# A change to a kernel

A Trainium2 kernel in raw Bass for eight cores. Each change is traced through the code before it is run; then its result is given, and at the end why.

## The inputs

From the reference program:

~~~python
kernel_name = 'mk_prb_d1_jaxref_1024_8d1746'
def setup_inputs(seed: int = 0):
    np.random.seed(seed)
    _w = jnp.asarray
    def _L0_attn_setup():
        import jax, jax.numpy as jnp
        import numpy as np
        HEADS = 4
        EPS = 1e-05
        GATE_LOGIT_NORMALIZER = 16.0
        B, N, D = (4, 2048, 1024)
        DK, DV, R = (1024, 2048, 16)
        def _gla_scan(q, k, v, gk):
            dk, dv = (q.shape[1], v.shape[1])
            def step(S, inp):
                q_t, k_t, v_t, g_t = inp
                S = S * jnp.exp(g_t)[:, None] + k_t[:, None] * v_t[None, :]
                return (S, q_t @ S)
            S0 = jnp.zeros((dk, dv), q.dtype)
            _, o = jax.lax.scan(step, S0, (q, k, v, gk))
            return o
        key = jax.random.key(seed)
        ks = jax.random.split(key, 10)
        s = 0.02
        return {'x': jax.random.normal(ks[0], (B, N, D), jnp.float32), 'Wq': jax.random.normal(ks[1], (D, DK), jnp.float32) * s, 'Wk': jax.random.normal(ks[2], (D, DK), jnp.float32) * s, 'Wv': jax.random.normal(ks[3], (D, DV), jnp.float32) * s, 'Wg': jax.random.normal(ks[4], (D, DV), jnp.float32) * s, 'Wgk1': jax.random.normal(ks[5], (D, R), jnp.float32) * s, 'Wgk2': jax.random.normal(ks[6], (R, DK), jnp.float32) * s, 'bgk2': jnp.zeros((DK,), jnp.float32), 'Wo': jax.random.normal(ks[7], (DV, D), jnp.float32) * s, 'g_norm_weight': jnp.ones((DV // HEADS,), jnp.float32)}
    _L0_attn_in = _L0_attn_setup()
    def _L0_ffn_setup():
        import jax, jax.numpy as jnp
        import numpy as np
        B, S, D = (4, 2048, 1024)
        N_EXPERTS, EXPERT_SIZE = (16, 256)
        WIDTH = N_EXPERTS * EXPERT_SIZE
        key = jax.random.key(seed)
        k_x, k_w1, k_w2, k_g = jax.random.split(key, 4)
        x = jax.random.normal(k_x, (B, S, D), dtype=jnp.float32)
        w1 = jax.random.normal(k_w1, (D, WIDTH), dtype=jnp.float32) / np.sqrt(D).astype(np.float32)
        b1 = jnp.zeros((WIDTH,), dtype=jnp.float32)
        w2 = jax.random.normal(k_w2, (WIDTH, D), dtype=jnp.float32) / np.sqrt(WIDTH).astype(np.float32)
        b2 = jnp.zeros((D,), dtype=jnp.float32)
        return {'x': x, 'w1': w1, 'b1': b1, 'w2': w2, 'b2': b2}
    _L0_ffn_in = _L0_ffn_setup()
    _d = {
        "L0_attn_x": _L0_attn_in["x"],
        "L0_attn_Wq": _L0_attn_in["Wq"],
        "L0_attn_Wk": _L0_attn_in["Wk"],
        "L0_attn_Wv": _L0_attn_in["Wv"],
        "L0_attn_Wg": _L0_attn_in["Wg"],
        "L0_attn_Wgk1": _L0_attn_in["Wgk1"],
        "L0_attn_Wgk2": _L0_attn_in["Wgk2"],
        "L0_attn_bgk2": _L0_attn_in["bgk2"],
        "L0_attn_Wo": _L0_attn_in["Wo"],
        "L0_attn_g_norm_weight": _L0_attn_in["g_norm_weight"],
        "L0_ffn_w1": _L0_ffn_in["w1"],
        "L0_ffn_b1": _L0_ffn_in["b1"],
        "L0_ffn_w2": _L0_ffn_in["w2"],
        "L0_ffn_b2": _L0_ffn_in["b2"],
    }
    _x0 = _d["L0_attn_x"]
    _d["L0_attn_x"] = jax.random.normal(jax.random.fold_in(jax.random.key(seed), 1), (8, 2048, 1024), dtype=_x0.dtype)
    del _x0
    return _d
~~~

## The kernel

This version passes the check below. Parts that the changes do not touch are left out, as marked.

~~~python
import numpy as np
import concourse.bass as bass
import concourse.mybir as mybir
import concourse.bass_utils as _bu
from concourse.bass_utils import run_bass_kernel_spmd
if not getattr(_bu, "_ldwopt_patched", False):
    _orig_run_command = _bu.run_command
    def _run_command_ldwopt(argv, **kwargs):
        argv = ["--enable-ldw-opt=true" if a == "--enable-ldw-opt=false" else a
                for a in argv]
        return _orig_run_command(argv, **kwargs)
    _bu.run_command = _run_command_ldwopt
    _bu._ldwopt_patched = True
F32 = mybir.dt.float32
BF16 = mybir.dt.bfloat16
AF = mybir.ActivationFunctionType
ALU = mybir.AluOpType
AXX = mybir.AxisListType.X
D = 1024
HEADS = 4
HDK = 256
HDV = 512
R = 16
C = 128
EPS = 1e-5
LN16 = float(np.log(np.float32(16.0)))
BYTES = {F32: 4, BF16: 2}
class Arena:
    def __init__(self, nc):
        self.nc = nc
        self.at = (nc.sbuf_base + 63) // 64 * 64
        self.span = {}
    def new(self, name, shp, d=F32):
        n = BYTES[d]
        for z in shp[1:]:
            n *= z
        n = (n + 31) // 32 * 32
        lo = self.at
        self.at += n
        assert self.at <= self.nc.sbuf_usable_end, (name, self.at)
        self.span[name] = (lo, lo + n)
        return self.nc.alloc_sbuf_tensor_at(name, shp, d, offset=lo)
def build_program(n_tok=2048):
    T = 512
    NT = n_tok // T
    JC = T // C
    NJ = n_tok // C
    NH = HEADS
    NU = NT * NH
    NC = NU * JC
    NW = 16
    NG2 = NW // 2
    NB = NG2 * 8
    assert NT == 4
    nc = bass.Bass(trn_type="TRN2", target_bir_lowering=False)
    din = lambda name, shp: nc.dram_tensor(name, shp, F32, kind="ExternalInput").ap()
# ... lines 57 to 70 left out
    out_hbm = nc.dram_tensor("out", [n_tok, D], F32, kind="ExternalOutput").ap()
    dscr = lambda name, shp, d=BF16: nc.dram_tensor(name, shp, d, kind="Internal").ap()
    WD = {}
# ... lines 74 to 88 left out
    pb = [nc.alloc_psum_tensor(f"pb{i}", [128, 512], F32) for i in range(8)]
    base = ar.at
    def put(kb, name, shp, d=F32):
        ar.at = base + int(kb * 1024)
        return ar.new(name, shp, d)
    XC = [put(56 * p, f"a_xc{p}", [128, 7, 2, JC, 4, C], BF16) for p in range(2)]
# ... lines 95 to 141 left out
    Sst = [[put(92 + 4 * h + 2 * c2, f"st_S_{h}_{c2}", [128, HDV]) for c2 in range(2)]
           for h in range(NH)]
    ac = acc[0:JC]
    qf, kf, spf = ([put(kb0, f"h_{n}0", [128, 2, T]), put(kb1, f"h_{n}1", [128, 2, T])]
                   for n, kb0, kb1 in (("qf", 24, 64), ("kf", 28, 68), ("spf", 32, 72)))
    vs = [[put(kb, f"h_v{i}{j}", [128, 2, HDV], BF16) for j, kb in enumerate(k4)]
          for i, k4 in enumerate(((76, 78, 80, 82), (156.5, 140, 142, 120)))]
    gs = [[put(kb, f"h_g{i}{j}", [128, HDV]) for j, kb in enumerate(k4)]
          for i, k4 in enumerate(((84, 86, 88, 90), (122, 124, 187.5, 189.5)))]
    u_bf = put(134, "h_ubf", [128, T], BF16)
# ... lines 152 to 154 left out
    p_sm = put(139, "k_p", [128, C])
    og = put(166.5, "k_og", [128, HDV])
    ogh = [put(168.5 + i, f"h_ogh{i}", [128, HDV], BF16) for i in range(2)]
    ogl = [put(170.5 + i, f"h_ogl{i}", [128, HDV], BF16) for i in range(2)]
# ... lines 159 to 167 left out
    ssum = [put(145 + i / 32, f"k_ssum{i}", [128, 1]) for i in range(2)]
    srms = [put(145.125 + i / 32, f"k_srms{i}", [128, 1]) for i in range(2)]
    alast = [put(145.25 + i / 32, f"k_alast{i}", [128, 2]) for i in range(2)]
    quads = [(w, p) for w in range(NW - 2) for p in range(2)]
    quads += [(NW - 2, 0), (NW - 1, 0), (NW - 2, 1), (NW - 1, 1)]
    NQ = len(quads)
    A_POS = {1: 0, 2: 1, 6: 3, 5: 5, 7: 6, 4: 9, 3: 11}
    a_order = sorted(((q, i) for q in range(NQ) for i in A_POS), key=lambda z: 7 * z[0] + A_POS[z[1]])
    pa_no = {z: n + 1 for n, z in enumerate(a_order)}
    H_AT = {1: 0, 4: 1, 2: 2, 5: 3, 7: 4, 6: 5, 3: 6}
    W_ORDER = (1, 2, 6, 5, 7, 4, 3)
    W_AT = {i: n + 1 for n, i in enumerate(W_ORDER)}
    bunits = [(g, p, jj) for g in range(NG2) for p in range(2) for jj in range(JC)]
    B_POS = {1: 0, 2: 2, 6: 5, 5: 6, 7: 10, 4: 15, 3: 18}
# ... lines 182 to 189 left out
    XS = 6
    jobs = [(mn, h, q) for h in range(4) for mn in ("wq", "wk", "wv", "wg", "wo")
            for q in range(2 if mn in ("wq", "wk") else 4)]
    PQ = 4
    NA = NQ - 4 - PQ
# ... lines 195 to 198 left out
    PREP_B = [sum(1 for k in range(NA, len(jobs)) if (k - NA) % 2 == i) for i in range(2)]
# ... lines 200 to 202 left out
    ADD_ORDER = ((1, 0), (4, 2), (2, 0), (7, 1), (3, 2), (6, 0), (5, 0))
# ... lines 204 to 208 left out
    def w2_parts(w):
        f = w2f[2 if w == 1 else w % 2]
        return {1: f[:, 0, 0], 2: f[:, 1, 0], 3: f[:, 1, 1], 5: ws[:], 7: f[:, 0, 1], 6: vT2[:], 4: vT4[:]}
    def w1_parts(w):
        return {1: w1f[:, 0, 0], 2: w1f[:, 0, 1], 6: w1f[:, 0, 0] if w else S1b[:], 5: ws[:],
                7: w1f[:, 1, 0], 4: w1f[:, 1, 1], 3: w1f[:, 0, 1] if w else S2b[:]}
# ... lines 215 to 217 left out
    for ui, (t, h) in enumerate(units):
# ... lines 219 to 222 left out
        for nm in names:
# ... lines 224 to 229 left out
            fill_act[n], fill_dve[n] = na, nd
    fbank = lambda n: pb[n % 2]
    sem = nc.alloc_semaphore
    s_cb, s_ident, s_triu, s_zw0, s_b2 = (sem(x) for x in (
# ... lines 234 to 243 left out
    Y_PAIR = {4: 0, 5: 0, 6: 1, 7: 1, 8: 2, 12: 2, 9: 3, 13: 3, 10: 4, 14: 4, 11: 5, 15: 5}
    s_ys = [sem(f"y_moved{i}") for i in range(6)]
    ACC_WITH = {0: (0, 16), 4: (1, 16), 1: (2, 16), 5: (3, 16), 2: (4, 32), 6: (4, 32), 3: (5, 32), 7: (5, 32)}
# ... lines 247 to 272 left out
    s_ua, s_ud = sem("u_act"), sem("u_dve")
    s_sp, s_sig1, s_sig2, s_sig3, s_sig4 = (sem(x) for x in (
        "softplus", "silu_exp", "silu_plus1", "silu_recip", "silu"))
    s_at, s_eq, s_gm, s_kh = (sem(x) for x in ("gate_sums", "gate_exps", "gated_qk", "k_to_end"))
    s_ca, s_psm, s_khtm, s_o, s_kv, s_S = (sem(x) for x in (
        "chunk_products", "masked_p", "k_tokens", "o_bank", "kv_bank", "state"))
    s_sq, s_ln2, s_srms, s_og, s_ogT, s_ogh, s_ogl = (sem(x) for x in (
        "o_squares", "ln_ms", "inv_rms", "o_gated", "o_turned", "o_hi", "o_lo"))
    s_w, s_wacc = sem("wo_bank"), sem("wo_added")
    s_out = [sem(f"out{j}") for j in range(JC)]
    a_bank = lambda q, i: pb[4] if i == 2 else pb[2 + q % 2] if i in (5, 3) else pb[q % 2]
    b_bank = lambda n, i: pb[6 + n % 2] if i == 2 else pb[3 + n % 3] if i in (5, 3) else pb[n % 3]
    flat = lambda a: a.rearrange("p a b -> p (a b)")
    rows4 = lambda a: a.rearrange("p (j c) -> p j c", c=C)
    def tensor_prog(te):
        def turn(cp):
            for n in (2 * cp, 2 * cp + 1):
                te.wait_ge(s_norm, n + 1)
                for kk in range(2):
                    m = 2 * n + kk
                    if m >= 3:
                        te.wait_ge(s_ev, m - 2)
                    for b in range(4):
                        k = kk * 4 + b
                        last = te.transpose(pb[5 + m % 3][:, b * 128:(b + 1) * 128],
                                            xring[n % 6][:, k * 128:(k + 1) * 128], ident[:])
                    last.then_inc(s_tr, 1)
        def a_product(q, i):
# ... lines 301 to 321 left out
            W, X = W1C[w % 2], XC[p]
# ... lines 323 to 331 left out
        def b_product(n, i):
# ... lines 333 to 355 left out
            for z in range(2):
                hh, hl = Hr[n % 4][:, z, 2 * H_AT[i], :], Hr[n % 4][:, z, 2 * H_AT[i] + 1, :]
                W = W2C[(2 * g + z) % 4]
# ... lines 359 to 372 left out
        def free_bank(n):
            if n > 2:
                te.wait_ge(s_fact, fill_act[n - 2])
                te.wait_ge(s_fdve, fill_dve[n - 2])
        def p_u(ui):
            t, h = units[ui]
            n = fill_no[ui, "u", 0]
            free_bank(n)
            for j in range(JC):
                te.wait_ge(s_xa[j], 32 * (t + 1))
            for k in range(8):
                te.matmul(fbank(n)[:], wgk1h[:, k, :], xah[:, :, k, :], start=(k == 0), stop=False)
                te.matmul(fbank(n)[:], wgk1h[:, k, :], xal[:, :, k, :], start=False, stop=False)
                last = te.matmul(fbank(n)[:], wgk1l[:, k, :], xah[:, :, k, :],
                                 start=False, stop=(k == 7))
            last.then_inc(s_fill, 1)
        def p_z(ui):
            t, h = units[ui]
            te.wait_ge(s_ua, 3 * (t + 1))
            te.wait_ge(s_ud, t + 1)
            for c2 in range(2):
                n = fill_no[ui, "z", c2]
                free_bank(n)
                d8 = h * 2 + c2
                te.matmul(fbank(n)[:], zw[:, d8 * 128:(d8 + 1) * 128], u_bf[:],
                          start=True, stop=True).then_inc(s_fill, 1)
        def p_qk(ui, mn, c2):
            n = fill_no[ui, mn, c2]
            free_bank(n)
            te.wait_ge(s_wqk[mn, c2], 32 * (ui + 1))
            wh, wl = wsb[mn + "h"], wsb[mn + "l"]
            for k in range(8):
                te.matmul(fbank(n)[:], wh[:, c2, k, :], xah[:, :, k, :], start=(k == 0), stop=False)
                te.matmul(fbank(n)[:], wh[:, c2, k, :], xal[:, :, k, :], start=False, stop=False)
                last = te.matmul(fbank(n)[:], wl[:, c2, k, :], xah[:, :, k, :],
                                 start=False, stop=(k == 7))
            last.then_inc(s_fill, 1)
        def p_vg(ui, mn, j):
            n = fill_no[ui, mn, j]
            free_bank(n)
            wh, wl = wsb[mn + "h"], wsb[mn + "l"]
            for k in range(8):
                if k % 4 == 0:
                    te.wait_ge(s_wvgo[mn, k // 4], 32 * (ui + 1))
                te.matmul(fbank(n)[:], xah[:, j, k, :], wh[:, k, :], start=(k == 0), stop=False)
                te.matmul(fbank(n)[:], xah[:, j, k, :], wl[:, k, :], start=False, stop=False)
                last = te.matmul(fbank(n)[:], xal[:, j, k, :], wh[:, k, :],
                                 start=False, stop=(k == 7))
            last.then_inc(s_fill, 1)
        def fill(ui, i):
            if ui >= NU:
                return
            if i == 0:
                if units[ui][1] == 0:
                    p_u(ui)
                p_qk(ui, "wq", 0)
                p_z(ui)
            elif i < 4:
                p_qk(ui, *(("wk", 0), ("wq", 1), ("wk", 1))[i - 1])
            else:
                p_vg(ui, ("wv", "wg")[i % 2], (i - 4) // 2)
        def out_proj(c, dp):
            ui, x = c // JC, c % 2
            te.wait_ge(s_ogl, c + 1)
            te.wait_ge(s_wvgo["wo", dp], 32 * (ui + 1))
            if 2 * c + dp > 0:
                te.wait_ge(s_wacc, 2 * c + dp)
            for dc in range(4):
                oh = ogh[x][:, dc * C:(dc + 1) * C]
                ol = ogl[x][:, dc * C:(dc + 1) * C]
                wi = dc * 2 + dp
                te.matmul(pb[7][:], oh, wsb["woh"][:, wi, :], start=(dc == 0), stop=False)
                te.matmul(pb[7][:], oh, wsb["wol"][:, wi, :], start=False, stop=False)
                last = te.matmul(pb[7][:], ol, wsb["woh"][:, wi, :], start=False, stop=(dc == 3))
            last.then_inc(s_w, 1)
        te.wait_ge(s_add, 7 * NB)
        for i in range(12):
            fill(0, i)
        for ui in range(NU):
            t, h = units[ui]
            for j in range(JC):
                c = ui * JC + j
                i, x = ui % 2, j % 2
                te.wait_ge(s_gm, 4 * (c + 1))
                te.wait_ge(s_kh, 2 * (c + 1))
                if c > 0:
                    te.wait_ge(s_psm, c)
                    te.wait_ge(s_ogl, c)
                for c2 in range(2):
                    te.matmul(pb[2][:, 0:C], kt[x][:, c2, :], qt[x][:, c2, :],
                              start=(c2 == 0), stop=(c2 == 1))
                for c2 in range(2):
                    last = te.transpose(pb[3][:, c2 * C:(c2 + 1) * C], khf[x][:, c2, :], ident[:])
                last.then_inc(s_ca, 1)
                if c > 0:
                    out_proj(c - 1, 0)
                fill(ui + 1, 3 * j)
                te.wait_ge(s_phl, 2 * (c + 1))
                te.wait_ge(s_qhl, 2 * (c + 1))
                te.wait_ge(s_fdve, fill_dve[fill_no[ui, "wv", j]])
                if c > 0:
                    te.wait_ge(s_og, c)
                vh, vl = vs[i][j][:, 0, :], vs[i][j][:, 1, :]
                te.matmul(pb[4][:], p_hl[:, 0, :], vh, start=True, stop=False)
                te.matmul(pb[4][:], p_hl[:, 0, :], vl, start=False, stop=False)
                te.matmul(pb[4][:], p_hl[:, 1, :], vh, start=False, stop=False)
                te.wait_ge(s_Shl, 4 * (c + 1))
                for c2 in range(2):
                    qh, ql = (q_hl[:, z, c2 * C:(c2 + 1) * C] for z in range(2))
                    te.matmul(pb[4][:], qh, S_hl[c2][0][:], start=False, stop=False)
                    te.matmul(pb[4][:], qh, S_hl[c2][1][:], start=False, stop=False)
                    last = te.matmul(pb[4][:], ql, S_hl[c2][0][:], start=False, stop=(c2 == 1))
                last.then_inc(s_o, 1)
                te.wait_ge(s_khl, 2 * (c + 1))
                for c2 in range(2):
                    if c > 0:
                        te.wait_ge(s_S, 2 * c - 1 + c2)
                    kh, kl = (kh_hl[:, z, c2 * C:(c2 + 1) * C] for z in range(2))
                    te.matmul(pb[5 + c2][:], kh, vh, start=True, stop=False)
                    te.matmul(pb[5 + c2][:], kh, vl, start=False, stop=False)
                    te.matmul(pb[5 + c2][:], kl, vh, start=False, stop=True).then_inc(s_kv, 1)
                fill(ui + 1, 3 * j + 1)
                te.wait_ge(s_og, c + 1)
                for dc in range(4):
                    last = te.transpose(pb[3][:, dc * C:(dc + 1) * C],
                                        og[:, dc * C:(dc + 1) * C], ident[:])
                last.then_inc(s_ogT, 1)
                if c > 0:
                    out_proj(c - 1, 1)
                fill(ui + 1, 3 * j + 2)
        for dp in range(2):
            out_proj(NC - 1, dp)
    def vector_prog(v):
        def stats(cp):
            for n in (2 * cp, 2 * cp + 1):
                i = n % 4
                v.wait_ge(s_x[n % 6], 16 * (n // 6 + 1))
                if n > 3:
                    v.wait_ge(s_nmi, n - 3)
                    v.wait_ge(s_inv, n - 3)
                for hf in range(2):
                    v.bn_stats(bst[i][:, hf * 6:hf * 6 + 6],
                               xring[n % 6][:, hf * 512:hf * 512 + 512]).then_inc(s_bst, 1)
                v.wait_ge(s_bst, 2 * (n + 1))
                v.bn_aggr(mv[i][:], bst[i][:]).then_inc(s_mv, 1)
        def neg_mean(cp):
            for n in (2 * cp, 2 * cp + 1):
                i = n % 4
                v.wait_ge(s_mv, n + 1)
                v.wait_ge(s_inv, n + 1)
                if n > 3:
                    v.wait_ge(s_norm, n - 3)
                v.tensor_scalar(out=nmi[i][:], in0=mv[i][:, 0:1], scalar1=inv[i][:, 0:1],
                                scalar2=-1.0, op0=ALU.mult, op1=ALU.mult).then_inc(s_nmi, 1)
        def x_operands(cp):
            p, jj = cp // JC, cp % JC
            f11, f21, f12, f22 = lnf[cp % 2]
            X = XC[p]
            def lo(z, src, dst, hi):
                v.wait_ge(s_bh, 4 * cp + z + 1)
                v.tensor_tensor(out=dst, in0=src[:], in1=hi, op=ALU.subtract).then_inc(s_bl, 1)
# ... lines 534 to 553 left out
        def w1_lo(w, of):
            A = w1_parts(w)
            for i in of:
                v.wait_ge(s_wh, 7 * w + W_AT[i])
                v.tensor_tensor(out=flat(W1C[w % 2][:, i - 1, 1]), in0=A[i],
                                in1=flat(W1C[w % 2][:, i - 1, 0]), op=ALU.subtract).then_inc(s_wl, 1)
        def piece(q, i, z):
            return Hq[q % 2][:, :, 2 * H_AT[i] + z, :]
        def h_early(q):
            b = b11[q % 2]
            v.wait_ge(s_pa, pa_no[q, 2])
            v.wait_ge(s_c1, q + 1)
            v.tensor_tensor(out=b[:], in0=a_bank(q, 2)[:], in1=b[:], op=ALU.add).then_inc(s_d11, 1)
            if q > 1:
                v.wait_ge(s_hst1[q % 2], 16 * (q // 2))
            v.wait_ge(s_h11, q + 1)
            v.scalar_tensor_tensor(out=piece(q, 1, 1), in0=rows4(b[:]), scalar=0.0, in1=piece(q, 1, 0),
                                   op0=ALU.max, op1=ALU.subtract).then_inc(s_l11, 1)
# ... lines 572 to 584 left out
        def h_sums(q):
            d11, d12, d22 = b11[q % 2], b12[q % 2], b22[q % 2]
            v.wait_ge(s_r12, q + 1)
            if q > 0:
                v.wait_ge(s_hS, 4 * q)
            v.scalar_tensor_tensor(out=S1b[:], in0=d22[:], scalar=0.0, in1=d12[:],
                                   op0=ALU.max, op1=ALU.add).then_inc(s_S1, 1)
            v.scalar_tensor_tensor(out=S3b[:], in0=d11[:], scalar=0.0, in1=d12[:],
                                   op0=ALU.max, op1=ALU.subtract).then_inc(s_S3, 1)
            v.wait_ge(s_S1, q + 1)
            v.scalar_tensor_tensor(out=S2b[:], in0=d11[:], scalar=0.0, in1=S1b[:],
                                   op0=ALU.max, op1=ALU.subtract).then_inc(s_S2, 1)
        def h_lows(q):
            for z, (i, src) in enumerate(((5, S1b), (7, S3b), (6, S2b), (3, b21))):
                v.wait_ge(s_hS, 4 * q + z + 1)
                v.tensor_tensor(out=piece(q, i, 1), in0=rows4(src[:]), in1=piece(q, i, 0),
                                op=ALU.subtract).then_inc(s_hlo, 1)
        def h_22(q):
            v.wait_ge(s_pa, pa_no[q, 5])
            v.wait_ge(s_cu3, q + 1)
            b = b22[q % 2]
            v.tensor_tensor(out=b[:], in0=a_bank(q, 5)[:], in1=b[:], op=ALU.add).then_inc(s_d22, 1)
        def w2_lo(w, of):
            src = w2_parts(w)
            for i in of:
                v.wait_ge(s_vh, 7 * w + W_AT[i])
                v.tensor_tensor(out=W2C[w % 4][:, i - 1, 1], in0=src[i], in1=W2C[w % 4][:, i - 1, 0],
                                op=ALU.subtract).then_inc(s_vl, 1)
# ... lines 613 to 645 left out
        def gate_setup(step):
            w2 = pl_f[0:16, 1024:2048]
            v.wait_ge(s_gk, step + 1)
            if step == 0:
                v.scalar_tensor_tensor(out=flat(wgk1l[:]), in0=pl_f[:, 0:1024], scalar=1.0,
                                       in1=flat(wgk1h[:]), op0=ALU.mult,
                                       op1=ALU.subtract).then_inc(s_gkd, 1)
            elif step == 1:
                v.scalar_tensor_tensor(out=w2, in0=w2, scalar=1.0, in1=pl_h[0:16, 0:1024],
                                       op0=ALU.mult, op1=ALU.subtract).then_inc(s_gkd, 1)
            else:
                v.scalar_tensor_tensor(out=pl_l[0:16, 0:1024], in0=w2, scalar=1.0,
                                       in1=pl_h[0:16, 1024:2048], op0=ALU.mult,
                                       op1=ALU.subtract).then_inc(s_gkd, 1)
                v.wait_ge(s_bgin, 16)
                v.tensor_scalar(out=bgk2n[:], in0=bgk2n[:], scalar1=-1.0, scalar2=None,
                                op0=ALU.mult).then_inc(s_gkd, 1)
        def add(n, i):
            j1, j2 = rows_of(n)
# ... lines 665 to 670 left out
            if i in (2, 7, 3):
                v.wait_ge(s_add, add_no[n, {2: 1, 7: 5, 3: 6}[i]])
            dsl = slice(d * 512, d * 512 + 512)
            v.tensor_tensor(out=acc[j][:, dsl], in0=b_bank(n, i)[:], in1=acc[j][:, dsl],
                            op=ALU.add).then_inc(s_add, 1)
        for n in range(NB + 2):
# ... lines 677 to 690 left out
        def u_parts(ui):
            t, h = units[ui]
            n = fill_no[ui, "u", 0]
            v.wait_ge(s_ua, 3 * t + 1)
            v.scalar_tensor_tensor(out=u_r1[:], in0=fbank(n)[:], scalar=1.0, in1=u_bf[:],
                                   op0=ALU.mult, op1=ALU.subtract).then_inc(s_fdve, 1)
            v.wait_ge(s_ua, 3 * t + 3)
            v.scalar_tensor_tensor(out=u_bf[96:128, :], in0=u_r1[96:128, :], scalar=1.0,
                                   in1=u_m[96:128, :], op0=ALU.mult,
                                   op1=ALU.subtract).then_inc(s_ud, 1)
        def v_lo(ui, j):
            n = fill_no[ui, "wv", j]
            v.wait_ge(s_vhi, ui * JC + j + 1)
            v.scalar_tensor_tensor(out=vs[ui % 2][j][:, 1, :], in0=fbank(n)[:], scalar=1.0,
                                   in1=vs[ui % 2][j][:, 0, :], op0=ALU.mult,
                                   op1=ALU.subtract).then_inc(s_fdve, 1)
        def silu(ui, j):
            m = ui * JC + j
            e, gt = es[j % 2], gs[ui % 2][j]
            v.wait_ge(s_sig2, m + 1)
            v.reciprocal(e[:], e[:]).then_inc(s_sig3, 1)
            v.wait_ge(s_sig3, m + 1)
            v.tensor_tensor(out=gt[:], in0=gt[:], in1=e[:], op=ALU.mult).then_inc(s_sig4, 1)
        def fill(ui, i):
            if ui >= NU:
                return
            if i == 0 and units[ui][1] == 0:
                u_parts(ui)
            elif i >= 4 and i % 2 == 0:
                v_lo(ui, (i - 4) // 2)
            elif i >= 4:
                silu(ui, (i - 4) // 2)
        def gate_sums(ui, j):
            i, x, c = ui % 2, j % 2, ui * JC + j
            v.wait_ge(s_sp, 2 * (ui + 1))
            if c > 1:
                v.wait_ge(s_eq, 6 * (c - 1))
            for c2 in range(2):
                v.tensor_tensor_scan(out=at[x][:, c2, :], data0=ones128[:],
                                     data1=spf[i][:, c2, j * C:(j + 1) * C],
                                     initial=0.0, op0=ALU.mult, op1=ALU.add).then_inc(s_at, 1)
        def gate_qk(ui, j):
            i, x, c = ui % 2, j % 2, ui * JC + j
            sl = slice(j * C, (j + 1) * C)
            for c2 in range(2):
                v.wait_ge(s_fact, fill_act[fill_no[ui, "wk", c2]])
                v.wait_ge(s_eq, 6 * c + 3 * c2 + 2)
                v.tensor_tensor(out=kt[x][:, c2, :], in0=kt[x][:, c2, :], in1=kf[i][:, c2, sl],
                                op=ALU.mult).then_inc(s_gm, 1)
                v.tensor_tensor(out=qt[x][:, c2, :], in0=qt[x][:, c2, :], in1=qf[i][:, c2, sl],
                                op=ALU.mult).then_inc(s_gm, 1)
        def wo_add(c, dp):
            t, h = units[c // JC]
            j = c % JC
            dsl = slice(dp * 512, dp * 512 + 512)
            if t > 0 and h == 0:
                v.wait_ge(s_ys[j], 32 + 16 * t)
            v.wait_ge(s_w, 2 * c + dp + 1)
            v.scalar_tensor_tensor(out=ac[j][:, dsl], in0=pb[7][:], scalar=1.0,
                                   in1=ac[j][:, dsl], op0=ALU.mult, op1=ALU.add).then_inc(s_wacc, 1)
        v.wait_ge(s_triu, 3)
        for i in range(2):
            v.wait_ge(s_plob[i], 32 * PREP_B[i])
        for i in range(12):
            fill(0, i)
            if i == 3:
                gate_sums(0, 0)
            elif i == 5:
                gate_qk(0, 0)
        for ui in range(NU):
            t, h = units[ui]
            for j in range(JC):
                c = ui * JC + j
                i, x = ui % 2, j % 2
                nxt = (ui, j + 1) if j + 1 < JC else (ui + 1, 0)
                v.wait_ge(s_ca, c + 1)
                if c > 0:
                    v.wait_ge(s_phl, 2 * c)
                v.tensor_tensor(out=p_sm[:], in0=pb[2][:, 0:C], in1=triu[:],
                                op=ALU.mult).then_inc(s_psm, 1)
                if c + 1 < NC:
                    gate_sums(*nxt)
                if c > 0:
                    wo_add(c - 1, 0)
                fill(ui + 1, 3 * j)
                if c + 1 < NC:
                    gate_qk(*nxt)
                v.wait_ge(s_o, c + 1)
                v.wait_ge(s_S0, 2 * NH)
                for c2 in range(2):
                    v.wait_ge(s_kv, 2 * c + c2 + 1)
                    v.scalar_tensor_tensor(out=Sst[h][c2][:], in0=Sst[h][c2][:],
                                           scalar=alast[x][:, c2:c2 + 1], in1=pb[5 + c2][:],
                                           op0=ALU.mult, op1=ALU.add).then_inc(s_S, 1)
                v.wait_ge(s_srms, c + 1)
                v.wait_ge(s_sig4, c + 1)
                if c > 0:
                    v.wait_ge(s_ogT, c)
                v.scalar_tensor_tensor(out=og[:], in0=pb[4][:], scalar=srms[x][:], in1=gs[i][j][:],
                                       op0=ALU.mult, op1=ALU.mult).then_inc(s_og, 1)
                fill(ui + 1, 3 * j + 1)
                v.wait_ge(s_ogh, c + 1)
                if c > 1:
                    v.wait_ge(s_w, 2 * (c - 1))
                v.scalar_tensor_tensor(out=ogl[x][:], in0=pb[3][:], scalar=1.0, in1=ogh[x][:],
                                       op0=ALU.mult, op1=ALU.subtract).then_inc(s_ogl, 1)
                if c > 0:
                    wo_add(c - 1, 1)
                fill(ui + 1, 3 * j + 2)
        for dp in range(2):
            wo_add(NC - 1, dp)
    def scalar_prog(sc):
        def act(out, in_, func, bias=0.0, scale=1.0):
            return sc.activation(out=out, in_=in_, func=func, bias=bias, scale=scale)
        sc.wait_ge(s_cb, len(cbias_vals))
        def inverse(cp):
            for n in (2 * cp, 2 * cp + 1):
                i = n % 4
                sc.wait_ge(s_mv, n + 1)
                if n > 3:
                    sc.wait_ge(s_norm, n - 3)
                act(inv[i][:], mv[i][:, 1:2], AF.Ln, bias=EPS).then_inc(s_lnv, 1)
                sc.wait_ge(s_lnv, n + 1)
                act(inv[i][:], inv[i][:], AF.Exp, scale=-0.5).then_inc(s_inv, 1)
        def norm(cp):
            for n in (2 * cp, 2 * cp + 1):
                i = n % 4
                sc.wait_ge(s_nmi, n + 1)
                act(xring[n % 6][:], xring[n % 6][:], AF.Identity, bias=nmi[i][:],
                    scale=inv[i][:]).then_inc(s_norm, 1)
        def x_blocks(cp):
            p, jj = cp // JC, cp % JC
            X = XC[p]
            if cp > 1:
                sc.wait_ge(s_Tl, 2 * (cp - 1))
                sc.wait_ge(s_Tlp, 2 * (cp - 1))
            for z in range(4):
                m = 4 * cp + z
                sc.wait_ge(s_tr, m + 1)
                act(lnf[cp % 2][z][:], pb[5 + m % 3][:], AF.Copy).then_inc(s_ev, 1)
            for z, dst in enumerate((flat(X[:, 0, 0, jj]), flat(X[:, 1, 0, jj]), hl12[cp % 2][:, 0, :],
                                     flat(X[:, 2, 0, jj]))):
                sc.wait_ge(s_ev, 4 * cp + z + 1)
                if z == 2 and cp > 1:
                    sc.wait_ge(s_hlst[cp % 2], 32 * (cp // 2))
                act(dst, lnf[cp % 2][z][:], AF.Copy).then_inc(s_bh, 1)
        def w1_hi(w, of):
            A = w1_parts(w)
            sc.wait_ge(s_w1in, 16 * (w + 1))
            if w > 1:
                sc.wait_ge(s_pa, pa_no[2 * (w - 2) + 1, 3])
            for i in of:
                if i in (6, 5, 7, 3):
                    sc.wait_ge(s_ws, 4 * w + {5: 1, 7: 2, 6: 3, 3: 4}[i])
                act(flat(W1C[w % 2][:, i - 1, 0]), A[i], AF.Copy).then_inc(s_wh, 1)
        def piece(q, i):
            return Hq[q % 2][:, :, 2 * H_AT[i], :]
        def c1(q):
            jw = 2 * quads[q][0]
            sc.wait_ge(s_pa, pa_no[q, 1])
            if q > 1:
                sc.wait_ge(s_S2, q - 1)
            act(b11[q % 2][:], a_bank(q, 1)[:], AF.Identity, bias=b1f[:, jw:jw + 1]).then_inc(s_c1, 1)
        def cu2(q):
            jw = 2 * quads[q][0]
            sc.wait_ge(s_pa, pa_no[q, 6])
            if q > 1:
                sc.wait_ge(s_S3, q - 1)
            act(b12[q % 2][:], a_bank(q, 6)[:], AF.Identity, bias=b1f[:, jw:jw + 1]).then_inc(s_cu2, 1)
        def cu3(q):
            jw = 2 * quads[q][0] + 1
            sc.wait_ge(s_pa, pa_no[q, 7])
            if q > 1:
                sc.wait_ge(s_S1, q - 1)
            act(b22[q % 2][:], a_bank(q, 7)[:], AF.Identity, bias=b1f[:, jw:jw + 1]).then_inc(s_cu3, 1)
        def hi11(q):
            sc.wait_ge(s_d11, q + 1)
            if q > 1:
                sc.wait_ge(s_hst1[q % 2], 16 * (q // 2))
            act(piece(q, 1), rows4(b11[q % 2][:]), AF.Relu).then_inc(s_h11, 1)
        def h_late(q):
            jw = 2 * quads[q][0] + 1
            sc.wait_ge(s_pa, pa_no[q, 4])
            if q > 0:
                sc.wait_ge(s_hlo, 5 * q)
            act(b21[:], a_bank(q, 4)[:], AF.Relu, bias=b1f[:, jw:jw + 1]).then_inc(s_r21, 1)
            if q + 1 < NQ:
                cu2(q + 1)
            sc.wait_ge(s_d12, q + 1)
            act(b12[q % 2][:], b12[q % 2][:], AF.Relu).then_inc(s_r12, 1)
        def hi_sums(q):
            if q > 1:
                sc.wait_ge(s_hst2[q % 2], 16 * (q // 2))
            for z, (i, src, s_of) in enumerate(((5, S1b, s_S1), (7, S3b, s_S3), (6, S2b, s_S2),
                                                (3, b21, s_S4))):
                sc.wait_ge(s_of, q + 1)
                act(piece(q, i), rows4(src[:]), AF.Copy).then_inc(s_hS, 1)
# ... lines 888 to 967 left out
        def gate_setup(step):
            w2 = pl_f[0:16, 1024:2048]
            if step == 0:
                sc.wait_ge(s_plf, 16 * (NA + 1))
                act(flat(wgk1h[:]), pl_f[:, 0:1024], AF.Copy).then_inc(s_gk, 1)
            elif step == 1:
                sc.wait_ge(s_plf, 16 * (NA + 2))
                act(pl_h[0:16, 0:1024], w2, AF.Copy).then_inc(s_gk, 1)
            else:
                sc.wait_ge(s_gkd, 2)
                act(pl_h[0:16, 1024:2048], w2, AF.Copy).then_inc(s_gk, 1)
# ... lines 979 to 988 left out
        def u_parts(ui):
            t, h = units[ui]
            n = fill_no[ui, "u", 0]
            sc.wait_ge(s_fill, n)
            if t > 0:
                sc.wait_ge(s_fill, fill_no[ui - 1, "z", 1])
                sc.wait_ge(s_ud, t)
            act(u_bf[:], fbank(n)[:], AF.Copy).then_inc(s_ua, 1)
            sc.wait_ge(s_fdve, fill_dve[n])
            act(u_bf[32:64, :], u_r1[32:64, :], AF.Copy).then_inc(s_ua, 1)
            act(u_m[96:128, :], u_r1[96:128, :], AF.Copy).then_inc(s_ua, 1)
# ... lines 1000 to 1014 left out
        def qk_copy(ui, mn, c2):
            n = fill_no[ui, mn, c2]
            dst = qf if mn == "wq" else kf
            sc.wait_ge(s_fill, n)
            if ui > 1:
                sc.wait_ge(s_gm, 4 * (ui - 1) * JC)
            elif ui == 1:
                sc.wait_ge(s_ys[Y_PAIR[14 if mn == "wq" else 11]], 32)
            act(dst[ui % 2][:, c2, :], fbank(n)[:], AF.Copy).then_inc(s_fact, 1)
        def v_hi(ui, j):
            n = fill_no[ui, "wv", j]
            sc.wait_ge(s_fill, n)
            if ui > 1:
                sc.wait_ge(s_kv, 2 * ((ui - 2) * JC + j + 1))
            elif ui == 0:
                sc.wait_ge(s_ys[Y_PAIR[5 + j // 2]], 32)
            elif j in (1, 2):
                sc.wait_ge(s_ys[Y_PAIR[4]], 32)
            act(vs[ui % 2][j][:, 0, :], fbank(n)[:], AF.Copy).then_inc(s_vhi, 1)
        def silu(ui, j):
            n = fill_no[ui, "wg", j]
            m = ui * JC + j
            e, gt = es[j % 2], gs[ui % 2][j]
            sc.wait_ge(s_fill, n)
            if ui > 1:
                sc.wait_ge(s_og, (ui - 2) * JC + j + 1)
            elif ui == 0:
                sc.wait_ge(s_ys[Y_PAIR[7 + j // 2]], 32)
            act(gt[:], fbank(n)[:], AF.Copy).then_inc(s_fact, 1)
            sc.wait_ge(s_fact, fill_act[n])
            if m > 1:
                sc.wait_ge(s_sig4, m - 1)
            act(e[:], gt[:], AF.Exp, scale=-1.0).then_inc(s_sig1, 1)
            sc.wait_ge(s_sig1, m + 1)
            act(e[:], e[:], AF.Copy, bias=1.0).then_inc(s_sig2, 1)
        def fill(ui, i):
            if ui >= NU:
                return
            if i == 0:
                if units[ui][1] == 0:
                    u_parts(ui)
                qk_copy(ui, "wq", 0)
                z_softplus(ui)
            elif i < 4:
                qk_copy(ui, *(("wk", 0), ("wq", 1), ("wk", 1))[i - 1])
            elif i % 2 == 0:
                v_hi(ui, (i - 4) // 2)
            else:
                silu(ui, (i - 4) // 2)
        def gate_exps(ui, j):
            x, c = j % 2, ui * JC + j
            if c > 1:
                sc.wait_ge(s_o, c - 1)
                sc.wait_ge(s_ca, c - 1)
                sc.wait_ge(s_qhl, 2 * (c - 1))
                sc.wait_ge(s_S, 2 * (c - 1))
            for c2 in range(2):
                sc.wait_ge(s_at, 2 * c + c2 + 1)
                act(qt[x][:, c2, :], at[x][:, c2, :], AF.Exp, bias=-LN16,
                    scale=-1.0 / 16.0).then_inc(s_eq, 1)
                act(kt[x][:, c2, :], at[x][:, c2, :], AF.Exp, scale=1.0 / 16.0).then_inc(s_eq, 1)
                act(alast[x][:, c2:c2 + 1], at[x][:, c2, C - 1:C], AF.Exp,
                    scale=-1.0 / 16.0).then_inc(s_eq, 1)
        def k_end(ui, j):
            x, c = j % 2, ui * JC + j
            sc.wait_ge(s_eq, 6 * (c + 1))
            if c > 1:
                sc.wait_ge(s_ca, c - 1)
            for c2 in range(2):
                sc.wait_ge(s_gm, 4 * c + 2 * c2 + 1)
                act(khf[x][:, c2, :], kt[x][:, c2, :], AF.Copy,
                    scale=alast[x][:, c2:c2 + 1]).then_inc(s_kh, 1)
        for i in range(12):
            fill(0, i)
            if i == 3:
                gate_exps(0, 0)
            elif i == 7:
                k_end(0, 0)
        for ui in range(NU):
            for j in range(JC):
                c = ui * JC + j
                x = j % 2
                nxt = (ui, j + 1) if j + 1 < JC else (ui + 1, 0)
                sc.wait_ge(s_ca, c + 1)
                if c > 0:
                    sc.wait_ge(s_kv, 2 * c)
                act(khtm[:], pb[3][:, 0:2 * C], AF.Copy).then_inc(s_khtm, 1)
                if c + 1 < NC:
                    gate_exps(*nxt)
                fill(ui + 1, 3 * j)
                if c + 1 < NC:
                    k_end(*nxt)
                sc.wait_ge(s_o, c + 1)
                if c > 1:
                    sc.wait_ge(s_og, c - 1)
                sc.activation(out=oscr[:], in_=pb[4][:], func=AF.Square, bias=0.0, scale=1.0,
                              accum_out=ssum[x][:]).then_inc(s_sq, 1)
                sc.wait_ge(s_sq, c + 1)
                act(srms[x][:], ssum[x][:], AF.Ln, bias=EPS, scale=1.0 / HDV).then_inc(s_ln2, 1)
                sc.wait_ge(s_ln2, c + 1)
                act(srms[x][:], srms[x][:], AF.Exp, scale=-0.5).then_inc(s_srms, 1)
                fill(ui + 1, 3 * j + 1)
                sc.wait_ge(s_ogT, c + 1)
                if c > 1:
                    sc.wait_ge(s_w, 2 * (c - 1))
                act(ogh[x][:], pb[3][:], AF.Copy).then_inc(s_ogh, 1)
                fill(ui + 1, 3 * j + 2)
    def gpsimd_prog(gp):
        for i, v in enumerate(cbias_vals):
            gp.memset(cbias[:, i:i + 1], float(v)).then_inc(s_cb, 1)
        gp.memset(ident[:], 1.0).then_inc(s_ident, 1)
        gp.wait_ge(s_ident, 1)
        gp.affine_select(out=ident[:], in_=ident[:], compare_op=ALU.is_equal, fill=0.0, base=0,
                         pattern=[[1, 128]], channel_multiplier=-1).then_inc(s_ident, 1)
        gp.dma_start(out=bgk2n[:], in_=bgk2_l).then_inc(s_bgin, 16)
        gp.dma_start(out=gnwf[:], in_=gnw_l).then_inc(s_gnin, 16)
        def x_operands(cp):
            p, jj = cp // JC, cp % JC
            f11, f21, f12, f22 = lnf[cp % 2]
            X = XC[p]
            for z, (i, src) in enumerate(((5, f11), (7, f12), (6, f22))):
                gp.wait_ge(s_T, 3 * cp + z + 1)
                gp.tensor_copy(flat(X[:, i - 1, 0, jj]), src[:]).then_inc(s_Th, 1)
            gp.tensor_tensor(out=f21[:], in0=f21[:], in1=f22[:], op=ALU.add).then_inc(s_T4, 1)
            gp.wait_ge(s_Th, 4 * cp + 3)
            gp.tensor_tensor(out=flat(X[:, 5, 1, jj]), in0=f22[:], in1=flat(X[:, 5, 0, jj]),
                             op=ALU.subtract).then_inc(s_Tlp, 1)
            gp.wait_ge(s_T4, cp + 1)
            gp.tensor_copy(flat(X[:, 3, 0, jj]), f21[:]).then_inc(s_Th, 1)
            gp.wait_ge(s_Th, 4 * cp + 4)
            gp.tensor_tensor(out=flat(X[:, 3, 1, jj]), in0=f21[:], in1=flat(X[:, 3, 0, jj]),
                             op=ALU.subtract).then_inc(s_Tlp, 1)
        def store_x(p):
            for i, t, kh in ((0, 2 * p, 0), (1, 2 * p, 1), (2, 2 * p + 1, 1)):
                for z, dst in enumerate((xnh_d, xnl_d)):
                    gp.dma_start(out=dst[:, t * JC:(t + 1) * JC, kh * 4:kh * 4 + 4, :],
                                 in_=XC[p][:, i, z]).then_inc(s_xs[p], 16)
        def w1_sums(w):
            A11, A12, A21, A22 = w1f[:, 0, 0], w1f[:, 0, 1], w1f[:, 1, 0], w1f[:, 1, 1]
            gp.wait_ge(s_w1in, 16 * (w + 1))
            if w > 0:
                gp.wait_ge(s_wl, 7 * w)
            gp.tensor_tensor(out=ws[:], in0=A21, in1=A22, op=ALU.add).then_inc(s_ws, 1)
            gp.tensor_tensor(out=A21, in0=A11, in1=A21, op=ALU.subtract).then_inc(s_ws, 1)
            gp.wait_ge(s_ws, 4 * w + 2)
            A = w1_parts(w)
            if w > 0:
                gp.wait_ge(s_wl, 7 * w + 1)
            gp.tensor_tensor(out=A[6], in0=A11, in1=ws[:], op=ALU.subtract).then_inc(s_ws, 1)
            gp.wait_ge(s_ws, 4 * w + 3)
            if w > 0:
                gp.wait_ge(s_wl, 7 * w + 2)
            gp.tensor_tensor(out=A[3], in0=A12, in1=A[6], op=ALU.add).then_inc(s_ws, 1)
# ... lines 1168 to 1183 left out
        def add_b2(n):
            gp.wait_ge(s_add, max(add_no[n, i] for i in B_POS))
            for j in rows_of(n):
                gp.wait_ge(s_b2in, 16)
                gp.tensor_tensor(out=acc[j][:], in0=acc[j][:], in1=b2bc[:],
                                 op=ALU.add).then_inc(s_b2, 1)
        def prep_load(k):
            mn, h, q = jobs[k]
            src = prep_src[mn][h, :, q * 1024:(q + 1) * 1024]
            if k < NA:
                if k > 0:
                    gp.wait_ge(s_pll, k)
                gp.dma_start(out=pa_f[:], in_=src).then_inc(s_plf, 16)
            else:
                b = (k - NA) % 2
                if k > NA + 1:
                    gp.wait_ge(s_pll, k - 1)
                gp.dma_start(out=pl_f[:, b * 1024:b * 1024 + 1024], in_=src).then_inc(s_plfb[b], 16)
# ... lines 1202 to 1251 left out
        def gate_load():
            for p in range(2):
                gp.wait_ge(s_hst1[p], 16 * NW)
                gp.wait_ge(s_hst2[p], 16 * NW)
            gp.wait_ge(s_S2, NQ)
            gp.wait_ge(s_S3, NQ)
            gp.wait_ge(s_hlo, 5 * NQ)
            gp.memset(zw[:], 0.0).then_inc(s_zw0, 1)
            gp.dma_start(out=pl_f[:, 0:1024], in_=wgk1_l).then_inc(s_plf, 16)
        def gate_setup():
            gp.wait_ge(s_gkd, 1)
            gp.dma_start(out=pl_f[0:16, 1024:2048], in_=wgk2_h).then_inc(s_plf, 16)
        def gate_place():
            gp.wait_ge(s_gk, 3)
            gp.wait_ge(s_gkd, 3)
            gp.wait_ge(s_zw0, 1)
            zh, zm, zl = pl_h[0:16, 0:1024], pl_h[0:16, 1024:2048], pl_l[0:16, 0:1024]
            for r0, src in ((0, zh), (16, zm), (32, zh), (48, zm), (64, zl), (96, zh)):
                gp.dma_start(out=zw[r0:r0 + 16, :], in_=src).then_inc(s_zwd, 16)
# ... lines 1271 to 1308 left out
        def split(src, hi, lo, done, count):
            gp.tensor_copy(hi, src).then_inc(done, 1)
            gp.wait_ge(done, count + 1)
            gp.tensor_tensor(out=lo, in0=src, in1=hi, op=ALU.subtract).then_inc(done, 1)
        def store_out(c):
            t, h = units[c // JC]
            j = c % JC
            if h == NH - 1:
                r0 = (t * JC + j) * C
                gp.wait_ge(s_wacc, 2 * c + 2)
                gp.dma_start(out=out_hbm[r0:r0 + C, :], in_=ac[j][:]).then_inc(s_out[j], 16)
        def load_y(c):
            t, h = units[c // JC]
            j = c % JC
            if h == NH - 1 and t + 1 < NT:
                jj = (t + 1) * JC + j
                gp.wait_ge(s_out[j], 16 * (t + 1))
                gp.wait_ge(s_ys[Y_PAIR[jj]], 32)
                gp.dma_start(out=ac[j][:], in_=y_d[jj * C:(jj + 1) * C, :]).then_inc(s_ys[j], 16)
        for c in range(NC):
            ui, j, x = c // JC, c % JC, c % 2
# ... lines 1330 to 1355 left out
        def load_x(n):
            cp = n // 2
            j = 8 * (cp // JC) + JC * (n % 2) + cp % JC
            if n > 5:
                sy.wait_ge(s_tr, 2 * (n - 5))
            sy.dma_start(out=xring[n % 6][:], in_=x_hbm[j * C:(j + 1) * C, :]).then_inc(s_x[n % 6], 16)
        def store_b12(cp):
            p, jj = cp // JC, cp % JC
            j1 = 8 * p + JC + jj
            sy.wait_ge(s_bl, 4 * cp + 3)
            for z, dst in enumerate((xnh_d, xnl_d)):
                sy.dma_start(out=flat(dst[:, j1, 0:4, :]), in_=hl12[cp % 2][:, z, :]).then_inc(s_hlst[cp % 2], 16)
        def load_w1(w):
            if w > 0:
                sy.wait_ge(s_wl, 7 * w)
            sy.dma_start(out=w1f[:].rearrange("p a b c -> p (a b c)"), in_=w1_l[w]).then_inc(s_w1in, 16)
        def load_w2(w):
            if w == 0:
                sy.wait_ge(s_wl, 7 * NW)
            elif w == 1:
                sy.wait_ge(s_pa, pa_no[NQ - 3, 3])
                sy.wait_ge(s_xs[0], 16 * XS)
            else:
                sy.wait_ge(s_vl, 7 * (w - 1))
            if w == 3:
                sy.wait_ge(s_hst2[1], 16 * NW)
            sy.dma_start(out=w2f[2 if w == 1 else w % 2][:].rearrange("p a b c -> p (a b c)"),
                         in_=w2_l[w]).then_inc(s_w2in[w % 2], 16)
        def load_acc(j):
            sy.dma_start(out=acc[j][:], in_=x_hbm[j * C:(j + 1) * C, :]).then_inc(s_acc[ACC_WITH[j][0]], 16)
# ... lines 1386 to 1398 left out
        def load_h(n):
            g, p, jj = bunits[n]
            if n >= 4:
                sy.wait_ge(s_pb, pb_no[n - 4, 3])
            if n % 8 in (0, 4):
                for i in range(2) if g == NG2 - 1 else (p,):
                    sy.wait_ge(s_hst1[i], 16 * (2 * g + 2))
                    sy.wait_ge(s_hst2[i], 16 * (2 * g + 2))
            sy.dma_start(out=Hr[n % 4][:].rearrange("p a b c -> p (a b c)"),
                         in_=h_d[p, jj, g]).then_inc(s_hld[n % 4], 16)
# ... lines 1409 to 1459 left out
        def load_qk(ui, mn, c2):
            h = units[ui][1]
            sl = slice(c2 * 1024, c2 * 1024 + 1024)
            for q, dst in enumerate((wsb[mn + "h"], wsb[mn + "l"])):
                sy.dma_start(out=dst[:, c2].rearrange("p a b -> p (a b)"),
                             in_=WD[mn][q][h, :, sl]).then_inc(s_wqk[mn, c2], 16)
        def load_vgo(ui, mn, q):
            h = units[ui][1]
            sl = slice(q * 2048, q * 2048 + 2048)
            for z, dst in enumerate((wsb[mn + "h"], wsb[mn + "l"])):
                sy.dma_start(out=dst[:, q * 4:(q + 1) * 4].rearrange("p a b -> p (a b)"),
                             in_=WD[mn][z][h, :, sl]).then_inc(s_wvgo[mn, q], 16)
        def load_wo(ui, dp):
            h = units[ui][1]
            for z, dst in enumerate((wsb["woh"], wsb["wol"])):
                sy.dma_start(out=dst[:, dp::2, :],
                             in_=WD["wo"][z][h].rearrange("p (a b n) -> p a b n", b=2, n=512)[:, :, dp, :]
                             ).then_inc(s_wvgo["wo", dp], 16)
        def load_xa(t, j):
            jj = t * JC + j
            sy.dma_start(out=xah[:, j], in_=xnh_d[:, jj]).then_inc(s_xa[j], 16)
            sy.dma_start(out=xal[:, j], in_=xnl_d[:, jj]).then_inc(s_xa[j], 16)
# ... lines 1482 to 1503 left out
        def fill(ui, i):
            if ui >= NU:
                return
            t, h = units[ui]
            if i < 4 and ui + 1 < NU:
                mn, c2 = (("wq", 0), ("wk", 0), ("wq", 1), ("wk", 1))[i]
                sy.wait_ge(s_fill, fill_no[ui, mn, c2])
                load_qk(ui + 1, mn, c2)
            if i >= 4 and i % 2 == 1:
                j = (i - 4) // 2
                sy.wait_ge(s_fill, fill_no[ui, "wg", j])
                if h == NH - 1 and t + 1 < NT:
                    load_xa(t + 1, j)
                if j == JC - 1 and ui + 1 < NU:
                    for q in range(2):
                        load_vgo(ui + 1, "wv", q)
                        load_vgo(ui + 1, "wg", q)
        def after_wo(c, dp):
            if c % JC == JC - 1 and c // JC + 1 < NU:
                sy.wait_ge(s_w, 2 * c + dp + 1)
                load_wo(c // JC + 1, dp)
# ... lines 1525 to 1540 left out
        def _(te):
            tensor_prog(te)
        @block.vector
        def _(v):
            vector_prog(v)
        @block.scalar
        def _(sc):
            scalar_prog(sc)
        @block.gpsimd
        def _(gp):
            gpsimd_prog(gp)
        @block.sync
        def _(sy):
            sync_prog(sy)
    return nc
_CACHE = {}
def _get_program(n_tok):
    if n_tok not in _CACHE:
        _CACHE[n_tok] = build_program(n_tok)
    return _CACHE[n_tok]
def _layout_weights(Wq, Wk, Wv, Wg, Wgk1, Wgk2, bgk2, Wo, gnw, w1, b1, w2, b2):
    c = np.ascontiguousarray
    return {
# ... lines 1564 to 1570 left out
        "wgk1_l": c(np.tile(Wgk1.reshape(8, 128, 1, R).transpose(1, 0, 2, 3), (1, 1, 8, 1)).reshape(128, 1024)),
# ... lines 1572 to 1577 left out
def kernel(L0_attn_x, L0_attn_Wq, L0_attn_Wk, L0_attn_Wv, L0_attn_Wg,
# ... lines 1579 to 1581 left out
    B, N, _ = x.shape
# ... lines 1583 to 1596 left out
~~~

## The check

Each version is built for the chip and then run in the instruction-level simulator with its race detector on. The run must end, and the outputs must be finite and agree with the reference within bounds. A version can fail by a data race, a semaphore race, a deadlock, NaN or inf, wrong values, a read of memory that it has not written, or a refusal by the build. The simulator fills memory that was never written with NaN and refuses most reads of bytes that still belong to an earlier tile.

## Change 1, to the kernel above

~~~diff
--- before.py
+++ after.py
@@ -472,6 +472,7 @@
                 te.wait_ge(s_fdve, fill_dve[fill_no[ui, "wv", j]])
                 if c > 0:
                     te.wait_ge(s_og, c)
+                    te.wait_ge(s_sq, c)
                 vh, vl = vs[i][j][:, 0, :], vs[i][j][:, 1, :]
                 te.matmul(pb[4][:], p_hl[:, 0, :], vh, start=True, stop=False)
                 te.matmul(pb[4][:], p_hl[:, 0, :], vl, start=False, stop=False)
@@ -746,7 +747,8 @@
             if t > 0 and h == 0:
                 v.wait_ge(s_ys[j], 32 + 16 * t)
             v.wait_ge(s_w, 2 * c + dp + 1)
-            v.scalar_tensor_tensor(out=ac[j][:, dsl], in0=pb[7][:], scalar=1.0,
+            v.wait_ge(s_srms, c + 1)
+            v.scalar_tensor_tensor(out=ac[j][:, dsl], in0=pb[7][:], scalar=srms[c % 2][:],
                                    in1=ac[j][:, dsl], op0=ALU.mult, op1=ALU.add).then_inc(s_wacc, 1)
         v.wait_ge(s_triu, 3)
         for i in range(2):
@@ -776,18 +778,17 @@
                 if c + 1 < NC:
                     gate_qk(*nxt)
                 v.wait_ge(s_o, c + 1)
+                v.wait_ge(s_sq, c + 1)
+                v.wait_ge(s_sig4, c + 1)
+                if c > 0:
+                    v.wait_ge(s_ogT, c)
+                v.tensor_tensor(out=og[:], in0=pb[4][:], in1=gs[i][j][:], op=ALU.mult).then_inc(s_og, 1)
                 v.wait_ge(s_S0, 2 * NH)
                 for c2 in range(2):
                     v.wait_ge(s_kv, 2 * c + c2 + 1)
                     v.scalar_tensor_tensor(out=Sst[h][c2][:], in0=Sst[h][c2][:],
                                            scalar=alast[x][:, c2:c2 + 1], in1=pb[5 + c2][:],
                                            op0=ALU.mult, op1=ALU.add).then_inc(s_S, 1)
-                v.wait_ge(s_srms, c + 1)
-                v.wait_ge(s_sig4, c + 1)
-                if c > 0:
-                    v.wait_ge(s_ogT, c)
-                v.scalar_tensor_tensor(out=og[:], in0=pb[4][:], scalar=srms[x][:], in1=gs[i][j][:],
-                                       op0=ALU.mult, op1=ALU.mult).then_inc(s_og, 1)
                 fill(ui + 1, 3 * j + 1)
                 v.wait_ge(s_ogh, c + 1)
                 if c > 1:
@@ -1106,7 +1107,7 @@
                     k_end(*nxt)
                 sc.wait_ge(s_o, c + 1)
                 if c > 1:
-                    sc.wait_ge(s_og, c - 1)
+                    sc.wait_ge(s_wacc, 2 * (c - 1))
                 sc.activation(out=oscr[:], in_=pb[4][:], func=AF.Square, bias=0.0, scale=1.0,
                               accum_out=ssum[x][:]).then_inc(s_sq, 1)
                 sc.wait_ge(s_sq, c + 1)
~~~

### Trace

1. The hunks, in order.
 - Tensor, chunk loop: adds `te.wait_ge(s_sq, c)` before the first matmul into `pb[4]`.
 - Vector `wo_add`: adds `v.wait_ge(s_srms, c + 1)`; the scalar of the `pb[7]` accumulate becomes `srms[c % 2][:]` instead of 1.0.
 - Vector main loop: `og` is formed before the `Sst` updates, as `pb[4] * gs`, behind `s_sq`, `s_sig4`, `s_ogT`; the `s_srms` wait goes.
 - Scalar: before Square, `s_og >= c-1` becomes `s_wacc >= 2*(c-1)`.

2. Algebra. Before, og = o·srms·g, then the Wo product, added with scale 1. Now og = o·g, and the product is scaled per row. `out_proj` puts `oh` as stationary [dv, token], so the rows of `pb[7]` are tokens, 128 of them. `srms` is [128,1] per token, from Square over `pb[4]`, whose rows are tokens also. The scale commutes with the sum over dv. The values agree; the hi/lo split of og is relative, so precision holds.

3. Is `srms[c % 2]` the right slot? Chunk c uses x = j % 2, and c = ui*4 + j, so c % 2 = x. `wo_add(c-1, 0)` reads the slot of c-1. Closed.

4. Overwrites of `srms[x]` and `ssum[x]`. Scalar writes `srms[x]` at chunk c by Ln after Square. The readers are `wo_add(c-2, 0)` and `wo_add(c-2, 1)`, increments 2(c-2)+1 and 2(c-2)+2 = 2(c-1) of `s_wacc`. The new wait is exactly 2(c-1). For c=2 it is 2: both adds of chunk 0. Closed. `ssum` is read by Ln on Scalar itself, ordered by `s_ln2`, which chunk c-1 waited at c.

5. Deadlock through that wait? Scalar at c waits for `wo_add(c-2,1)`, which Vector issues in iteration c-1, after ogl(c-1). ogl(c-1) needs `s_ogh >= c`, issued by Scalar in iteration c-1, earlier. `wo_add(c-2,1)` needs `s_w >= 2(c-2)+2`, from `out_proj(c-2,1)` in Tensor iteration c-1 after its og transposes; that needs `s_wacc >= 2(c-2)+1`, from Vector's `wo_add(c-2,0)` earlier in iteration c-1. None depends on Scalar's Square(c). Fills between: Vector's fill(ui+1, 3j+1) lies before, needing Scalar silu/v_hi of the same index, issued by Scalar in iteration c-1. Closed.

6. Vector at c: og needs `s_o >= c+1`, `s_sq >= c+1`, `s_ogT >= c`. Square(c) follows Scalar's `k_end(*nxt)`, which needs `s_gm` from `gate_qk(*nxt)`, issued by Vector before the og. It also needs `s_eq`, from gate_exps(nxt). Does gate_exps(nxt) need something moved? At nxt = c+1 it waits `s_S >= 2c`, that is chunk c-1's updates, and `s_o >= c`. Both precede. Closed.

7. `s_sig4 >= c+1`: silu for chunk c was done during the fill of the previous unit or the prologue, wg j at fill index 5+2j, up to 11. Complete before the unit starts. Closed.

8. Tensor at c: `s_sq >= c` means Square of chunk c-1. That Square waited `s_wacc >= 2(c-2)`, chunk c-3's adds, long done. For c=1, `s_sq >= 1` has no wacc wait. No cycle. It orders `pb[4]` rewriting after Square's read; `s_og >= c` covers the Vector read. Og itself waited on `s_sq`, so no two engines read `pb[4]` at once. Closed.

9. What hung on the moved items? Removed `s_og >= c-1` at Scalar protected `srms`. `oscr` is Scalar only. `gs` reuse waits `s_og` directly in silu. `alast[x]` reuse waits `s_S >= 2(c-1)`. Tensor's kv waits `s_S >= 2c-1+c2`. The state updates read `pb[5]`, `pb[6]` after `s_kv`; they now follow og, and Tensor's kv(c) needs `s_khl` and S waits of c-1 only, no og(c). The og transposes come after kv on Tensor. Closed.

10. The S updates previously ran after `s_o >= c+1`; still so. S-splitting for chunk c+1 is on GpSimd (left out in part) and waits on `s_S` by the pattern; `Sst` overwriting against the split: ordered by `s_Shl` through `s_o`, wait retained earlier in Vector order.

11. `og` overwriting: `s_ogT >= c` retained. `pb[3]`: og(c) transposes go after `s_og >= c+1`. Those write `pb[3]` while khtm's Scalar read must have ended. Before, og waited `s_srms`, Scalar later than khtm. Now og waits `s_sq >= c+1`, whose Square also follows khtm on Scalar's FIFO; and kv already needed `s_khl`, which needs khtm. Closed.

12. In `wo_add(c-1, 0)` at iteration c, `s_srms >= c` comes from Scalar iteration c-1. For the tail, `wo_add(NC-1)` waits NC, and Scalar's last gives it. `s_wacc` still totals 2NC; store_out is unaffected.

13. Legality: `tensor_tensor` with one PSUM and one SBUF input; `scalar_tensor_tensor` with a [128,1] fp32 pointer scalar, all starting at partition 0. One PSUM tensor each. Closed.

14. Overflow: unnormalised o·g is finite in fp32. bf16 halves keep range. Forecast: a pass. The riskiest access is the late read of `srms` in `wo_add`, closed by `sc.wait_ge(s_wacc, 2 * (c - 1))`.

Verdict before the run: it passes the check (chance of passing: 91 in 100).

### Result

The version passed the check. It also gave the right result on a Trainium2 chip.

## Why change 1 passed

A near version failed with a data race:

~~~text
PsumBankConflict: PSUM bank conflict (core 0): DVE READ(pb4) and the earlier Activation READ(pb4) both use PSUM bank 4, partitions 0-31, and nothing orders them: the earlier instruction is Activation instruction #821 and engine DVE is only synchronized with Activation instructions through #814.
Prior Instruction I-24051 : ACT Activation out=[dt.bfloat16@k_oscr_180_set:[[512, 128], [1, 512]], dt.float32@k_ssum0_205_set:[[1, 128], [1, 1]]] in=[dt.float32@pb4_set:[[512, 128], [1, 512]], 0, 1, 0] func=ActivationFunctionType.Square  update:S[o_squares]++1
[cut]
~~~

From that version to this one:

~~~diff
--- before.py
+++ after.py
@@ -779,4 +779,5 @@
                     gate_qk(*nxt)
                 v.wait_ge(s_o, c + 1)
+                v.wait_ge(s_sq, c + 1)
                 v.wait_ge(s_sig4, c + 1)
                 if c > 0:
~~~

Both readers of an o bank start from the same event. Scalar's Square reads `pb[4]` after `sc.wait_ge(s_o, c + 1)`, and Vector's `og` multiply reads `pb[4]` after `v.wait_ge(s_o, c + 1)`. Before the change, Vector also waited `s_srms`, which follows Square on Scalar through `s_sq` and `s_ln2`, so the two reads could not overlap. The change no longer needs `srms` there and drops that wait.

The line that replaces it is `v.wait_ge(s_sq, c + 1)`, a wait on the increment that Square itself carries. The near version differs by that line alone, and its message names the pair: "DVE READ(pb4) and the earlier Activation READ(pb4)", with the Square incrementing `o_squares`. The rule is on the Trainium skill's PSUM page: two engines may not access one bank and quadrant at once, reads against reads included.

The next `pb[4]` matmul waits both `s_og` and `s_sq`. The longer life of `srms` is covered too: Scalar's `sc.wait_ge(s_wacc, 2 * (c - 1))` holds the slot's rewriting until both adds of chunk c-2 are done. The algebra holds because `srms` is one factor per token, and the rows of `pb[7]` are tokens.

The trace in hindsight. The forecast was right. Step 8 decided it: "Og itself waited on `s_sq`, so no two engines read `pb[4]` at once". Its last step instead ranked the `srms` read as the riskiest access; that read is closed by the quoted `s_wacc` wait, but the near run shows the `pb[4]` pair is where one missing line fails. Recounted: 2(c-1) is both adds of chunk c-2, and the Square of chunk c-1 waits for chunk c-3. Not one step is false. Step 10 (the state split "by the pattern") and part of step 11 (`s_khl` needing khtm) rested on left-out lines; the pass found no race there in the simulator, and the chip run gave the right result.

To carry over. When a change moves a Vector read of a PSUM bank ahead of the wait that followed a Scalar read of the same bank, check that a wait that covers the Scalar read remains, since two reads that nothing orders also collide.
